# A change to a kernel

A Trainium2 kernel in raw Bass. Each change is traced through the code before it is run; then its result is given, and at the end why.

## The inputs

From the reference program:

~~~python
kernel_name = 'mk_conv_preact_d2_conv_nhwc64_81653b'
_drawn_inputs = setup_inputs
def setup_inputs(seed: int = 0):
    np.random.seed(seed)
    _w = jnp.asarray
    def _rec_inputs():
        import jax
        import jax.numpy as jnp
        _gk = jax.random.key(seed)
        x = -0.000125 + 0.9999 * jax.random.normal(jax.random.fold_in(_gk, 1), (8, 256, 256, 64), jnp.float32)
        return x
    x = _rec_inputs()
    def _L0_conv_setup():
        import jax, jax.numpy as jnp
        import numpy as np
        B, H, W, C = (8, 256, 256, 64)
        M1, M2 = (32, 32)
        SCALE = 1.0 / (C * C)
        def _compl_mul2d(inp, weights):
            return jnp.einsum('bxyi,ioxy->bxyo', inp, weights)
        key = jax.random.key(seed)
        ku, k1, k2, k3, k4 = jax.random.split(key, 5)
        u = jax.random.normal(ku, (B, H, W, C), dtype=jnp.float32)
        wshape = (C, C, M1, M2)
        w_pos_r = SCALE * jax.random.normal(k1, wshape, dtype=jnp.float32)
        w_pos_i = SCALE * jax.random.normal(k2, wshape, dtype=jnp.float32)
        w_neg_r = SCALE * jax.random.normal(k3, wshape, dtype=jnp.float32)
        w_neg_i = SCALE * jax.random.normal(k4, wshape, dtype=jnp.float32)
        return {'u': u, 'w_pos_r': w_pos_r, 'w_pos_i': w_pos_i, 'w_neg_r': w_neg_r, 'w_neg_i': w_neg_i}
    _L0_conv_all = _L0_conv_setup()
    _L0_conv_in = {k: v for k, v in _L0_conv_all.items() if k in ('w_pos_r', 'w_pos_i', 'w_neg_r', 'w_neg_i', )}
    del _L0_conv_all
    def _L1_conv_setup():
        import jax, jax.numpy as jnp
        import numpy as np
        from jax import lax
        N, H, W, C_IN = (16, 112, 112, 64)
        C_OUT, KSIZE, STRIDE, PAD = (64, 3, 1, 1)
        key = jax.random.key(seed)
        kx, kw = jax.random.split(key)
        x = jax.random.normal(kx, (N, H, W, C_IN), dtype=jnp.float32)
        fan_in = KSIZE * KSIZE * C_IN
        fan_out = KSIZE * KSIZE * C_OUT
        std = np.sqrt(2.0 / (fan_in + fan_out)).astype(np.float32)
        kernels = jax.random.normal(kw, (C_OUT, KSIZE, KSIZE, C_IN), dtype=jnp.float32) * std
        return {'x': x, 'kernels': kernels, 'mode': 0}
    _L1_conv_all = _L1_conv_setup()
    _L1_conv_in = {k: v for k, v in _L1_conv_all.items() if k in ('kernels', )}
    del _L1_conv_all
    return {
        "x": x,
        "L0_conv_w_pos_r": _L0_conv_in["w_pos_r"],
        "L0_conv_w_pos_i": _L0_conv_in["w_pos_i"],
        "L0_conv_w_neg_r": _L0_conv_in["w_neg_r"],
        "L0_conv_w_neg_i": _L0_conv_in["w_neg_i"],
        "L1_conv_kernels": _L1_conv_in["kernels"],
    }
def setup_inputs(seed=0):
    import zlib
    import numpy as np
    out = dict(_drawn_inputs(seed))
    spreads = {}
    factors = {'L0_conv_w_pos_r': 64.0,
     'L0_conv_w_pos_i': 64.0,
     'L0_conv_w_neg_r': 64.0,
     'L0_conv_w_neg_i': 64.0}
    for name, (base, spread) in spreads.items():
        noise = np.random.default_rng([zlib.crc32(name.encode()), seed]).standard_normal(out[name].shape)
        drawn = base * np.exp(spread * noise) if base else spread * noise
        out[name] = jnp.asarray(drawn.astype(out[name].dtype))
    for name, factor in factors.items():
        out[name] = (out[name] * factor).astype(out[name].dtype)
    return out
~~~

## The kernel

This version passes the check below. Parts that the changes do not touch are left out, as marked.

~~~python
import numpy as np
import concourse.bass as bass
from concourse import mybir
from contextlib import ExitStack
F32 = mybir.dt.float32
F32R = mybir.dt.float32r
F16 = mybir.dt.float16
ALU = mybir.AluOpType
ACT = mybir.ActivationFunctionType
AX = mybir.AxisListType
P = 128
B, H, W, C = 8, 256, 256, 64
NKX, NKY = 64, 32
NPIX = H * W
GRP = 2
NORM = float(GRP * NPIX)
EPS = 1e-5
RC = 16
CPI = H // RC
NCH = B * CPI
GIVEN = 1
KC = 4
MC = KC * NKY
WSCALE = 8192.0
CW = {}
# ... lines 26 to 30 left out
NCONST = _at
def constants():
    cst = np.zeros((P, NCONST), np.float64)
    def put(name, a):
        cst[:, CW[name][0]:CW[name][1]] = np.asarray(a).reshape(P, -1)
# ... lines 36 to 63 left out
class Chain:
    def __init__(self, eng, sem, before, steps):
        self.eng, self.sem, self.before, self.steps, self.n = eng, sem, before, steps, 0
    def __call__(self, ins):
        self.n += 1
        ins.then_inc(self.sem, 1)
        self.eng.wait_ge(self.sem, self.before + self.n)
    def end(self):
        assert self.n == self.steps, self.n
def program(nc, x, w_pos_r, w_pos_i, w_neg_r, w_neg_i, ker, cst_in, out):
    modes_x = nc.dram_tensor("modes_x", [B, P, NKX * NKY], F32, kind="Internal").ap()
    modes_o = nc.dram_tensor("modes_o", [3, B, NKX, NKY * C], F32, kind="Internal").ap()
    with ExitStack() as ctx:
        sb = lambda name, shape, dt=F32: ctx.enter_context(nc.sbuf_tensor(name, shape, dt))
        sem = lambda name: ctx.enter_context(nc.semaphore(name))
        ps = ctx.enter_context(nc.psum_tensor("ps", [P, 8, 512], F32))
# ... lines 80 to 91 left out
        with ExitStack() as ctx_am:
            room = ctx_am.enter_context(nc.sbuf_tensor("room", [P, 2 * C * MC], F32))
            w_first = [ctx_am.enter_context(nc.semaphore(f"w_in{u}")) for u in range(2)]
# ... lines 95 to 97 left out
def setup(nc, cst_in, ker, ps, cst, con, ones, halves, taps, w_sq, fi_hi, fi_lo):
    with ExitStack() as ctx:
        kw = ctx.enter_context(nc.sbuf_tensor("kw", [C, 9, 2, C], F32))
        w_part = ctx.enter_context(nc.sbuf_tensor("w_part", [P, 1], F32))
        w_junk = ctx.enter_context(nc.sbuf_tensor("w_junk", [P, 3 * 4 * C], F32))
        raw = ctx.enter_context(nc.sbuf_tensor("raw_taps", [P, 3, 4 * C], F32))
        sem = lambda name: ctx.enter_context(nc.semaphore(name))
# ... lines 105 to 108 left out
        def _(sync):
            sync.dma_start(cst[:, :], cst_in).then_inc(consts_in, 16)
            for r in range(2):
                sync.dma_start(kw[:, :, r, :], ker.rearrange("o y x i -> o (y x) i")).then_inc(kernels_in, 16)
        @block.tensor
        def _(pe):
            pe.wait_ge(consts_in, 16)
            pe.wait_ge(kernels_in, 32)
            ident64 = con("ident")[0:C, 0:C]
            for tap in range(9):
                last = nc.tensor.transpose(ps[:, tap // 8, (tap % 8) * C:(tap % 8 + 1) * C],
                                           kw[:, tap, :, :].rearrange("o r i -> o (r i)"), ident64)
            last.then_inc(turned, 1)
            pe.wait_ge(squared, 1)
            pe.wait_ge(filled, 2)
            nc.tensor.matmul(ps[:, 2, 0:1], halves[:, :], w_part[:, :], start=True, stop=True).then_inc(summed, 1)
        @block.vector
        def _(dve):
# ... lines 127 to 143 left out
            nc.vector.tensor_copy(part(0), raw[:, 0, :])
            nc.vector.tensor_copy(part(1), raw[:, 2, :]).then_inc(squared, 1)
            dve.wait_ge(squared, 2)
            nc.vector.tensor_tensor(raw[:, 0, :], raw[:, 0, :], raw[:, 2, :], ALU.add).then_inc(filled, 1)
# ... lines 148 to 158 left out
def weight_chunks(w_pair):
    return [w.rearrange("i o (m k) y -> m i o (k y)", k=KC) for w in w_pair]
def phase_a(nc, x, w_pos, modes_x, ps, con, con_in, ident, ones, mean0, dev0, room, w_first):
    NX = 8
    CB = 4
    CG = 16
    KB = 8
    NTR, NHG, NKB = C // CB, C // CG, NKY // KB
    FIRST = (0, 3)
    POOL_ADDS = (6, 9, 12, 15)
    DVE_ADDS = tuple(n for n in range(CPI) if n not in FIRST + POOL_ADDS)
    NDA, NPA = len(DVE_ADDS), len(POOL_ADDS)
    HDFT_AT = (1, 3, 6, 9)
    TURN_AT = (10, 11, 12, 13)
    SUMS_AT = 15
    RED_AT = 1
    x_v = x.rearrange("b (n r) (p j) c -> (b n) p r (j c)", r=RC, j=2)
    with ExitStack() as ctx:
        sb = lambda name, shape, dt=F32: ctx.enter_context(nc.sbuf_tensor(name, shape, dt))
        sem = lambda name: ctx.enter_context(nc.semaphore(name))
# ... lines 179 to 199 left out
        STATS = 6
# ... lines 201 to 204 left out
            def load(n, u):
                for half in (slice(0, RC // 2), slice(RC // 2, RC)):
                    sync.dma_start(xt[:, u, half, :], x_v[n][:, half]).then_inc(x_in[u], 16)
# ... lines 208 to 222 left out
        def _(pe):
            def over_h(b, q):
                pe.wait_ge(gh_even, b * (NTR // 2) + NTR // 2)
                pe.wait_ge(gh_odd, b * (NTR // 2) + NTR // 2)
                pe.wait_ge(xh_evac, b * NHG + (q + 1))
                pe.wait_ge(xc_ready, b + GIVEN)
                for n, (g, f) in enumerate(((0, 0), (0, 1), (1, 0), (1, 1))):
                    lo = 64 * g + 32 * f
                    last = nc.tensor.matmul(ps[:, 6 + q % 2, :], fh[:, g, f, :],
                                            gh[:, CG * q:CG * (q + 1), lo:lo + NKY], start=(n == 0), stop=(n == 3))
                last.then_inc(hdft_done, 1)
            def turn_modes(b, q):
                pe.wait_ge(xh_evac, b * NHG + (NHG + 2))
                pe.wait_ge(xc_evac, b * NKB + (q + 1))
                for i in range(KB // 2):
                    ky = KB * q + 2 * i
                    last = nc.tensor.transpose(ps[:, 2 + q % 2, i * P:(i + 1) * P],
                                               xh[:, ky:ky + 2, :].rearrange("p y c -> p (y c)"), ident)
                last.then_inc(mode_turned, 1)
            def sums(b):
                pe.wait_ge(xc_evac, b * NKB + (NKB + 2))
                pe.wait_ge(red_ready, b + 1 + GIVEN)
                nc.tensor.matmul(ps[:, 6, 0:1], red4[:, :, :, :].rearrange("p a g e -> p (a g e)"),
                                 ones[:, 0:1], start=True, stop=True)
                nc.tensor.matmul(ps[:, 6, 1:2], con("pair_re"), xc[:, 0, 0:1],
                                 start=True, stop=True).then_inc(sums_done, 1)
            def rest(b, n):
                if n in HDFT_AT:
                    over_h(b, HDFT_AT.index(n))
                if n in TURN_AT:
                    turn_modes(b, TURN_AT.index(n))
                if n == SUMS_AT:
                    sums(b)
            def image(b, first=False):
                for n in range(CPI):
                    pe.wait_ge(x_in[n % NX], (b * (CPI // NX) + n // NX) * 32 + 32)
                    pe.wait_ge(dft_evac, b * CPI + (n + 1))
                    for j in range(2):
                        for g in range(2):
                            last = nc.tensor.matmul(ps[64 * g:64 * g + 64, n % 2, :], fw[:, j, :],
                                                    xt[:, n % NX, 8 * g:8 * g + 8, C * j:C * j + C],
                                                    start=(j == 0), stop=(j == 1))
                    last.then_inc(dft_done, 1)
                    if not first:
                        rest(b - 1, n)
                pe.wait_ge(dft_evac, b * CPI + (CPI + 2))
                for q in range(NTR):
                    if q >= 4:
                        pe.wait_ge((gh_even, gh_odd)[q % 2], b * (NTR // 2) + ((q - 4) // 2 + 1))
                    for i in range(CB):
                        last = nc.tensor.transpose(ps[:, 2 + q % 4, i * P:(i + 1) * P], gw[:, CB * q + i, :], ident)
                    last.then_inc(turned, 1)
# ... lines 275 to 280 left out
        def _(act):
            def take_modes(b, q):
                if q == 0:
                    act.wait_ge(xc_stored, b * 16 + 16)
                act.wait_ge(mode_turned, b * NKB + (q + 1) + GIVEN)
                bank = ps[:, 2 + q % 2, :].rearrange("p (y f k) -> p f k y", y=KB // 2, f=2)
                for f in range(2):
                    for e in range(2):
                        last = nc.scalar.activation(xc[C * f:C * f + C, :, KB * q + e:KB * (q + 1):2],
                                                    bank[C * e:C * e + C, f, :, :], ACT.Copy)
                last.then_inc(xc_evac, 1)
            def image(b, first=False):
                for n in range(CPI):
                    act.wait_ge(x_in[n % NX], (b * (CPI // NX) + n // NX) * 32 + 32)
                    if n in FIRST:
                        act.wait_ge(acc_summed[FIRST.index(n)], b + GIVEN)
                        to = acc[:, FIRST.index(n), :]
                    elif n in POOL_ADDS:
                        act.wait_ge(sq_pool_added, b * NPA + POOL_ADDS.index(n) + GIVEN)
                        to = sq[:, 2, :]
                    else:
                        k = DVE_ADDS.index(n)
                        act.wait_ge(sq_added, b * NDA + max(k - 1, 0) + GIVEN)
                        to = sq[:, k % 2, :]
                    nc.scalar.activation(to, xt[:, n % NX, :, :].rearrange("p r e -> p (r e)"),
                                         ACT.Square).then_inc(sq_done, 1)
                    if not first and n - 1 in TURN_AT:
                        take_modes(b - 1, TURN_AT.index(n - 1))
                act.wait_ge(hdft_done, b * NHG + GIVEN)
                for q in range(0, NTR, 2):
                    act.wait_ge(turned, b * NTR + (q + 1) + GIVEN)
                    nc.scalar.activation(gh[:, CB * q:CB * (q + 1), :].rearrange("p c k -> p (c k)"),
                                         ps[:, 2 + q % 4, :], ACT.Copy).then_inc(gh_even, 1)
# ... lines 314 to 320 left out
            def add(b, n):
                if n in DVE_ADDS:
                    k = DVE_ADDS.index(n)
                    dve.wait_ge(sq_done, b * CPI + (n + 1))
                    dve.wait_ge(sq_added, b * NDA + k + GIVEN)
                    nc.vector.tensor_tensor(acc[:, 0, :], acc[:, 0, :], sq[:, k % 2, :], ALU.add).then_inc(sq_added, 1)
            def reduce(b, i):
                if i == 0:
                    dve.wait_ge(sq_added, b * NDA + NDA + GIVEN)
                    dve.wait_ge(red_ready, b + GIVEN)
                else:
                    dve.wait_ge(sq_pool_added, b * NPA + NPA + GIVEN)
                nc.vector.tensor_reduce(red[:, i, :], acc[:, i, :].rearrange("p (m g e) -> p g m e", g=C // GRP, e=GRP),
                                        AX.XY, ALU.add).then_inc(acc_summed[i], 1)
            def group(b):
                for i in range(2):
                    dve.wait_ge(acc_summed[i], b + 1 + GIVEN)
                dve.wait_ge(sums_done, b + GIVEN)
                for a in range(2):
                    part = lambda i: red[:, i, :].unsqueeze(2).broadcast_to([P, C // GRP, GRP])
                    last = nc.vector.tensor_tensor(red4[:, a, :, :], part(0), part(1), ALU.add)
                last.then_inc(red_ready, 1)
            def take_h(b, q):
                if q == 0:
                    dve.wait_ge(mode_turned, b * NKB + GIVEN)
                dve.wait_ge(hdft_done, b * NHG + (q + 1) + GIVEN)
                nc.vector.tensor_copy(xh[:, :, CG * q:CG * (q + 1)],
                                      ps[:, 6 + q % 2, :].rearrange("p (c y) -> p y c", c=CG)).then_inc(xh_evac, 1)
# ... lines 349 to 359 left out
            def rest(b, n):
                if n == RED_AT:
                    reduce(b, 1)
                    group(b)
                if n - 1 in HDFT_AT:
                    take_h(b, HDFT_AT.index(n - 1))
            def image(b, first=False):
                dve.wait_ge(turned, b * NTR + GIVEN)
                for n in range(CPI):
                    dve.wait_ge(dft_done, b * CPI + (n + 1))
                    nc.vector.tensor_copy(gw[:, :, 8 * n:8 * n + 8],
                                          ps[:, n % 2, :].rearrange("p (r c) -> p c r", c=C)).then_inc(dft_evac, 1)
                    if 1 <= n < CPI - 1:
                        add(b, n - 1)
                    if not first:
                        rest(b - 1, n)
                dve.wait_ge(hdft_done, b * NHG + GIVEN)
                for q in range(1, NTR, 2):
                    dve.wait_ge(turned, b * NTR + (q + 1) + GIVEN)
                    nc.vector.tensor_copy(gh[:, CB * q:CB * (q + 1), :].rearrange("p c k -> p (c k)"),
                                          ps[:, 2 + q % 4, :]).then_inc(gh_odd, 1)
                add(b, CPI - 2)
                if not first:
                    stats(b - 1)
                reduce(b, 0)
# ... lines 385 to 397 left out
            def adds(b):
                for k, n in enumerate(POOL_ADDS):
                    pool.wait_ge(sq_done, b * CPI + (n + 1))
                    pool.wait_ge(sq_pool_added, b * NPA + k + GIVEN)
                    nc.gpsimd.tensor_tensor(acc[:, 1, :], acc[:, 1, :], sq[:, 2, :], ALU.add).then_inc(sq_pool_added, 1)
            def store(b):
                pool.wait_ge(xc_ready, b + 1 + GIVEN)
                pool.dma_start(modes_x[b], xc[:, :, :].rearrange("p k y -> p (k y)")).then_inc(xc_stored, 16)
# ... lines 406 to 412 left out
def phase_m(nc, w_pos, w_neg, modes_x, modes_o, ps, con, con_in, dev0, room, w_first):
    NM = NKX // KC
    NW = 4
    TQ = 4
    KT = NKY // TQ
    with ExitStack() as ctx:
        sb = lambda name, shape, dt=F32: ctx.enter_context(nc.sbuf_tensor(name, shape, dt))
        sem = lambda name: ctx.enter_context(nc.semaphore(name))
# ... lines 421 to 437 left out
        HALF = NM // 2
        @block.sync
        def _(sync):
            def load_w(sign, m_half, u):
                for ri in range(2):
                    sync.dma_start(wt(u)[C * ri:C * ri + C, :, :], w_v[sign][ri][m_half]).then_inc(w_in[u], 16)
            def load_x(m, u):
                sync.dma_start(xs[:, u, :, :], xs_v[m]).then_inc(xs_in[u], 16)
            def multiplied(n):
                sync.wait_ge(o_done, n * KC + (KC + GIVEN))
# ... lines 448 to 524 left out
def phase_b(nc, x, out, modes_x, modes_o, ps, con, con_in, ident, ones, halves, taps, w_sq, mean0, dev0, fi_hi, fi_lo):
    RB = 8
    NB = H // RB
    BB = 4
    NIT = NB // BB
    OB = 2
    NY = H // 4
    RING = 16
    ZW = W + 2
    PH = P
    PARTS = (2, 3, 0, 1)
    NP = len(PARTS)
    NV = NP - 1
    NOT = NKY // 8
    NTB = C // 4
    NF = 3
    Y0, S0, CV = 0, 2, 4
    x_v = x.rearrange("b (n r) (p j) c -> b n p j r c", r=RC, j=2)
    out_v = out.rearrange("b (n r) (p j) c -> b n p r (j c)", r=RB, j=2)
    with ExitStack() as ctx:
        sb = lambda name, shape, dt=F32: ctx.enter_context(nc.sbuf_tensor(name, shape, dt))
        sem = lambda name: ctx.enter_context(nc.semaphore(name))
# ... lines 547 to 555 left out
        zh = sb("b_zh", [P, RING, NP, PH], F16)
        zl = sb("b_zl", [P, RING, NP, PH], F16)
        wh = sb("b_wh", [P, NP, 4, C], F16)
        wl = sb("b_wl", [P, NP, 4, C], F16)
        next_wh = sb("b_next_wh", [P, NP, 4, C], F16)
        next_wl = sb("b_next_wl", [P, NP, 4, C], F16)
        wc = sb("b_wc", [P, 2, C])
        m1 = sb("b_m1", [P, RB * C])
        diag = sb("b_diag", [P, C])
        seed = sb("b_seed", [1, OB, 8])
        mrow = sb("b_mrow", [P, C])
        next_mrow = sb("b_next_mrow", [P, C])
        ob = sb("b_ob", [P, OB, RB, 2 * C])
        col = {n: sc[:, i:i + 1] for i, n in enumerate(
            ("a_rest", "a_ky0", "a_mirror", "a_dc", "part", "dc", "mean", "mean_d", "var", "sd", "sigma", "rstd",
             "w1", "w2", "fro", "froot", "f", "inv_f", "sigma_f", "neg_inv_f", "next_rstd", "next_inv_f", "next_neg_inv_f"))}
        om_in, xm_in = sem("om_in"), sem("xm_in")
        x_in = [sem(f"bx_in{u}") for u in range(2)]
        oc_turned, oc_evac = sem("oc_turned"), sem("oc_evac")
        part_ready, group_done, var_ready, sd_ready = map(sem, ("part_ready", "group_done", "b_var_ready", "sd_ready"))
        sig_done, fro_ready, froot_ready = map(sem, ("sig_done", "fro_ready", "froot_ready"))
        mean_ready, mrow_done, om_fixed, next_ready = map(sem, ("mean_ready", "mrow_done", "om_fixed", "next_ready"))
        f_ready, next_wh_ready = sem("f_ready"), sem("next_wh_ready")
        rstd_ready, scale_ready, wh_ready, wl_ready = map(sem, ("rstd_ready", "scale_ready", "wh_ready", "wl_ready"))
        t_done, t_hi, t_lo, ts_ready = map(sem, ("t_done", "t_hi", "t_lo", "ts_ready"))
        y_done, y_evac, v_sum, v_diff = map(sem, ("y_done", "y_evac", "v_sum", "v_diff"))
        m1_evac, m1_ready = sem("m1_evac"), sem("m1_ready")
        z_hi, z_lo, conv_done, out_evac = map(sem, ("z_hi", "z_lo", "conv_done", "out_evac"))
        out_stored = [sem(f"out_stored{u}") for u in range(OB)]
        bstep, cleared = sem("bstep"), sem("cleared")
        block = ctx.enter_context(nc.Block())
        YG = 8
        YE = 2
        SLOT = 4
        CG = NP + 1
        STEPS = 36
        y_order = lambda last: [[n for n in (2 * kk + 3, 2 * kk + 4) if not (last and n >= 2 * BB)] for kk in range(BB)]
        t_banks_of = lambda bn: 6 if isinstance(bn, int) and bn == 0 else 2
        T_AT = {(kk, i): [5 * kk + i + 1] for kk in range(BB - 1) for i in range(-1, NP)}
        T_AT[BB - 2, NP - 1].append(NTB - 1)
        @block.sync
        def _(sync):
            def load_x(b, n, u):
                for j in range(2):
                    sync.dma_start(xt[:, u, j, :, :], x_v[b, n][:, j]).then_inc(x_in[u], 16)
            def body(b, it, last=False, more=True):
                for kk in range(BB):
                    if kk % 2 == 0 and not (last and not more):
                        sync.wait_ge(y_done, b * NY + it * (2 * BB) + (2 * kk + 4 + YG))
                        if last:
                            load_x(b + 1, kk // 2, kk // 2)
                        else:
                            load_x(b, it * 2 + (kk // 2 + 2), kk // 2)
                    sync.wait_ge(out_evac, b * (NV * NB) + it * (NV * BB) + NV * (kk + 1) + NV)
                    sync.dma_start(out_v[b, it * BB + kk], ob[:, kk % OB, :, :]).then_inc(out_stored[kk % OB], 16)
            def image(b, more=True):
                with sync.Fori(0, NIT - 1) as it:
                    body(b, it)
                body(b, NIT - 1, last=True, more=more)
# ... lines 615 to 625 left out
        def _(pe):
            def turn_modes(bn, q):
                if q == 0:
                    pe.wait_ge(om_in, bn * 64 + 64)
                    pe.wait_ge(t_lo, bn * NTB + GIVEN)
                if q >= 2:
                    pe.wait_ge(oc_evac, bn * NOT + (q - 1))
                for i in range(4):
                    ky = 8 * q + 2 * i
                    last = nc.tensor.transpose(ps[:, S0 + q % 2, i * P:(i + 1) * P],
                                               om[:, 0, ky:ky + 2, :].rearrange("p y c -> p (y c)"), ident)
                last.then_inc(oc_turned, 1)
            def group_sums(bn):
                pe.wait_ge(part_ready, bn + 1 + GIVEN)
                nc.tensor.matmul(ps[:, S0, 0:1], con("pair_all"), col["part"], start=True, stop=True)
                nc.tensor.matmul(ps[:, S0, 1:2], con("pair_re"), col["dc"], start=True, stop=True).then_inc(group_done, 1)
            def norm_sums(bn):
                pe.wait_ge(var_ready, bn + 1)
                nc.tensor.matmul(ps[:, S0, 2:3], halves[:, :], col["var"], start=True, stop=True).then_inc(sig_done, 1)
                pe.wait_ge(mean_ready, bn + 1)
                nc.tensor.matmul(ps[:, S0 + 1, 0:C], ones[:, :], diag[:, :], start=True, stop=True).then_inc(mrow_done, 1)
            def t_bank(bn, q):
                if q == 0:
                    pe.wait_ge(om_fixed, bn + 1)
                    pe.wait_ge(fro_ready, bn + 1)
                if q >= t_banks_of(bn):
                    pe.wait_ge(t_lo, bn * NTB + (q - t_banks_of(bn) + 1) + GIVEN)
                for i in range(2):
                    for half in range(2):
                        c = 2 * q + i + half * (C // 2)
                        last = nc.tensor.matmul(ps[64 * half:64 * half + 64, S0 + q % t_banks_of(bn), i * H:(i + 1) * H],
                                                om[:, :, :, c].rearrange("p f y -> p (f y)"), con("eh"),
                                                start=True, stop=True)
                last.then_inc(t_done, 1)
            def y_bank(b, it, n):
                u = (n // 4) % 2
                if n % 4 == 0:
                    pe.wait_ge(x_in[u], b * (CPI // 2 * 32) + it * 32 + (n // 8 * 32 + 32))
                pe.wait_ge(ts_ready, b * NB + it * BB + (n // 2 + 1) + GIVEN)
                pe.wait_ge(y_evac, b * NY + it * (2 * BB) + (n + 1))
                bank = Y0 + n % 2
                for k in range(2):
                    r = (n % 4) * 4 + 2 * k
                    for jj in range(2):
                        j = 1 - jj
                        nc.tensor.matmul(ps[:, bank, k * W + jj * P:k * W + (jj + 1) * P],
                                         xt[:, u, j, r:r + 2, :].rearrange("p r c -> p (r c)"), ident, is_transpose=True,
                                         start=(k == 0 and jj == 0), stop=False, skip_group_check=True)
                for k in range(2):
                    r = (n % 2) * 4 + 2 * k
                    for f in (fi_hi, fi_lo):
                        last = nc.tensor.matmul(ps[:, bank, k * W:(k + 1) * W],
                                                ts[:, (n // 2) % 4, r:r + 2, :].rearrange("p r c -> p (r c)"), f[:, :],
                                                start=False, stop=(f is fi_lo and k == 1), skip_group_check=True)
                last.then_inc(y_done, 1)
            def product(b, it, kk, i, first_block, last_block):
                blocks = b * NB + it * BB + kk
                if i == 0:
                    pe.wait_ge(z_lo, b * NY + it * (2 * BB) + (2 * kk + (2 if last_block else 3)) + SLOT)
                    if first_block:
                        pe.wait_ge(wh_ready, b + 1)
                        pe.wait_ge(wl_ready, b + 1)
                    pe.wait_ge(m1_evac, blocks + GIVEN)
                else:
                    pe.wait_ge(out_evac, blocks * NV + i)
                pairs = range(4 * kk - (0 if first_block else 1), 4 * kk + (4 if last_block else 5))
                pairs = sorted(pairs, key=lambda q: not 4 * kk <= q < 4 * kk + 4)
                part = PARTS[i]
                n, total = 0, 3 * len(pairs)
                for z, w in ((zh, wh), (zl, wh), (zh, wl)):
                    for pair in pairs:
                        row = 2 * pair - 1 - RB * kk
                        q0, q1 = max(0, -row), min(4, RB - row)
                        last = nc.tensor.matmul(
                            ps[:, CV + i, (row + q0) * C:(row + q1) * C],
                            z[:, pair % RING, part, :],
                            w[:, part, q0:q1, :].rearrange("p q o -> p (q o)"),
                            start=(n == 0), stop=(n == total - 1), skip_group_check=True)
                        n += 1
                last.then_inc(conv_done, 1)
            def body(b, it, number=None, more=True):
                last = number == NIT - 1
                for kk, banks in enumerate(y_order(last)):
                    for n in banks:
                        y_bank(b, it, n)
                    at = (number, kk) if more else None
                    for i in range(-1, NP):
                        if i >= 0:
                            product(b, it, kk, i, number == 0 and kk == 0, last and kk == BB - 1)
                        if i == 1:
                            if at in ((0, 2), (0, 3)):
                                turn_modes(b + 1, 2 * kk - 4)
                                turn_modes(b + 1, 2 * kk - 3)
                            if at == (2, 0):
                                group_sums(b + 1)
                            if at == (2, 1):
                                norm_sums(b + 1)
                        if last and more:
                            for q in T_AT.get((kk, i), ()):
                                t_bank(b + 1, q)
                            if kk == BB - 1:
                                for n in {1: (0, 1), 2: (2,)}.get(i, ()):
                                    y_bank(b + 1, 0, n)
            def image(b, more=True):
                body(b, 0, 0, more)
                body(b, 1, 1, more)
                body(b, 2, 2, more)
                with pe.Fori(3, NIT - 1) as it:
                    body(b, it)
                body(b, NIT - 1, NIT - 1, more)
            for q in range(NOT):
                turn_modes(0, q)
            group_sums(0)
            norm_sums(0)
            for q in range(NTB):
                t_bank(0, q)
            for n in range(NF):
                y_bank(0, 0, n)
            with pe.Fori(0, B - 1) as b:
                image(b)
            image(B - 1, more=False)
        def z_slot(t, n):
            return t[:, (2 * n) % RING:(2 * n) % RING + 2, :, :].rearrange("p k v e -> p (k v e)")
        def v_slot(n):
            return vb[:, n % 4, :, :, :].rearrange("p k v e -> p (k v e)")
        @block.scalar
        def _(act):
            def load_om(bn):
                act.wait_ge(t_done, bn * NTB + GIVEN)
                for form in range(2):
                    for ri in range(2):
                        act.dma_start(om[NKX * ri:NKX * ri + NKX, form, :, :].rearrange("p y o -> p (y o)"),
                                      modes_o[form + ri, bn]).then_inc(om_in, 16)
            def load_xm(bn):
                act.wait_ge(part_ready, bn + GIVEN)
                act.dma_start(xm[:, :, :].rearrange("p k y -> p (k y)"), modes_x[bn]).then_inc(xm_in, 16)
            def take_modes(bn, q):
                if q == 0:
                    act.wait_ge(part_ready, bn + GIVEN)
                act.wait_ge(oc_turned, bn * NOT + (q + 1))
                bank = ps[:, S0 + q % 2, :].rearrange("p (y f k) -> p f k y", y=4, f=2)
                for f in range(2):
                    last = nc.scalar.activation(oc[C * f:C * f + C, :, 8 * q:8 * q + 8:2], bank[0:C, f, :, :], ACT.Copy)
                for f in range(2):
                    last = nc.scalar.activation(oc[C * f:C * f + C, :, 8 * q + 1:8 * q + 8:2], bank[C:P, f, :, :], ACT.Copy)
                last.then_inc(oc_evac, 1)
            def roots(bn):
                act.wait_ge(var_ready, bn + 1)
                nc.scalar.activation(col["sd"], col["var"], ACT.Sqrt).then_inc(sd_ready, 1)
                act.wait_ge(fro_ready, bn + 1)
                nc.scalar.activation(col["froot"], col["fro"], ACT.Sqrt).then_inc(froot_ready, 1)
            def high_weights(bn):
                act.wait_ge(f_ready, bn + 1)
                if not isinstance(bn, int):
                    act.wait_ge(wh_ready, bn)
                nc.scalar.activation(next_wh[:, :, :, :], taps[:, :, :, :], ACT.Copy, scale=col["f"]).then_inc(next_wh_ready, 1)
            def t_high(bn, q):
# ... lines 783 to 791 left out
                last.then_inc(t_hi, 1)
            def rows(b, it, m):
                act.wait_ge(y_done, b * NY + it * (2 * BB) + (2 * m + 2))
                nc.scalar.activation(ts[:, m % 4, :, :], th[:, bass.ds(it * (BB * RB) + m * RB, RB), :].bitcast(F32), ACT.Copy)\
                    .then_inc(ts_ready, 1)
            def first_rows(bn, m):
                if m == 0:
                    act.wait_ge(t_lo, bn * NTB + NTB + GIVEN)
                rows(bn, 0, m)
            def take_y(b, it, n):
                act.wait_ge(y_done, b * NY + it * (2 * BB) + (n + 1 + YG))
                for s in (v_sum, v_diff):
                    act.wait_ge(s, b * NY + it * (2 * BB) + (n - 1 + SLOT))
                nc.scalar.activation(yb[:, n % 2, :, 1:1 + W], ps[:, Y0 + n % 2, :].rearrange("p (k w) -> p k w", k=2),
                                     ACT.Copy, scale=col["rstd"]).then_inc(y_evac, 1)
            def high(b, it, n, blocks):
                for s in (v_sum, v_diff):
                    act.wait_ge(s, b * NY + it * (2 * BB) + (n + 1 + SLOT))
                act.wait_ge(conv_done, blocks * NP + CG)
                nc.scalar.activation(z_slot(zh, n), v_slot(n), ACT.Copy).then_inc(z_hi, 1)
            def take_m1(b, it, kk):
                act.wait_ge(conv_done, b * (NP * NB) + it * (NP * BB) + (NP * kk + 1) + CG)
                act.wait_ge(out_evac, b * (NV * NB) + it * (NV * BB) + NV * kk + 1)
                nc.scalar.activation(m1[:, :], ps[:, CV, :], ACT.Copy, scale=col["inv_f"]).then_inc(m1_evac, 1)
            def low_weights(b):
                act.wait_ge(next_ready, b + 1)
                act.wait_ge(conv_done, b * (NP * NB) + CG)
                nc.scalar.activation(wl[:, :, :, :], next_wl[:, :, :, :], ACT.Copy).then_inc(wl_ready, 1)
            def body(b, it, number=None, more=True):
                last = number == NIT - 1
                for kk, banks in enumerate(y_order(last)):
                    t_banks = lambda i: T_AT.get((kk, i), ()) if last and more else ()
                    blocks = b * NB + it * BB + (kk - 1)
                    if number == 0 and kk == 0:
                        low_weights(b)
                    if not (last and kk + 3 >= BB):
                        rows(b, it, kk + 3)
                    for n in banks:
                        take_y(b, it, n)
                    for q in t_banks(-1):
                        t_high(b + 1, q)
                    if number == 0 and kk == 0:
                        act.wait_ge(scale_ready, b + 1)
                    take_m1(b, it, kk)
                    for n in banks[:1]:
                        high(b, it, n, blocks)
                    for q in t_banks(0):
                        t_high(b + 1, q)
                    for n in banks[1:]:
                        high(b, it, n, blocks)
                    for i in range(1, NP):
                        for q in t_banks(i):
                            t_high(b + 1, q)
                    if last and more and kk == BB - 1:
                        first_rows(b + 1, 0)
                        act.wait_ge(rstd_ready, b + 2)
                        take_y(b + 1, 0, 0)
                        first_rows(b + 1, 1)
                        take_y(b + 1, 0, 1)
                        high(b + 1, 0, 0, blocks - 1)
                        take_y(b + 1, 0, 2)
                        high(b + 1, 0, 1, blocks - 1)
                        first_rows(b + 1, 2)
                        high(b + 1, 0, 2, blocks - 1)
                    at = (number, kk) if more else None
                    if at == (0, 0):
                        load_om(b + 1)
                    if at == (0, 1):
                        load_xm(b + 1)
                    if at in ((0, 2), (0, 3)):
                        take_modes(b + 1, 2 * kk - 4)
                        take_modes(b + 1, 2 * kk - 3)
                    if at == (2, 2):
                        roots(b + 1)
                    if at == (NIT - 1, 0):
                        high_weights(b + 1)
            def image(b, more=True):
                body(b, 0, 0, more)
                body(b, 1, 1, more)
                body(b, 2, 2, more)
                with act.Fori(3, NIT - 1) as it:
                    body(b, it)
                body(b, NIT - 1, NIT - 1, more)
# ... lines 875 to 893 left out
        def _(dve):
            v = nc.vector
            def terms_rest(bn, step):
                dve.wait_ge(oc_evac, bn * NOT + NOT)
                dve.wait_ge(xm_in, bn * 16 + 16)
                step(v.tensor_tensor(col["dc"], oc[:, 0, 0:1], xm[:, 0, 0:1], ALU.add))
                step(v.scalar_tensor_tensor(xm[:, :, 1:], xm[:, :, 1:], 2.0, oc[:, :, 1:], ALU.mult, ALU.add))
            def sum_rest(bn, step):
                step(v.scalar_tensor_tensor(xm[:, :, 1:], xm[:, :, 1:], 1.0, oc[:, :, 1:], ALU.mult, ALU.mult,
                                            accum_out=col["a_rest"]))
# ... lines 904 to 913 left out
                step(v.scalar_tensor_tensor(col["part"], col["a_rest"], 2.0, col["w2"], ALU.mult, ALU.add))
                v.memset(sc[:, 47:48], 0.0).then_inc(part_ready, 1)
            def moments(bn, step):
                dve.wait_ge(group_done, bn + 1)
                step(v.tensor_scalar(col["mean_d"], ps[:, S0, 1:2], 1.0 / NORM, None, ALU.mult))
                step(v.tensor_tensor(col["mean"], col["mean_d"], mean0[:, bass.ds(bn, 1)], ALU.add))
                step(v.scalar_tensor_tensor(col["w1"], ps[:, S0, 0:1], 1.0 / NPIX, dev0[:, bass.ds(bn, 1)], ALU.mult, ALU.add))
                step(v.tensor_tensor(col["w2"], col["mean_d"], col["mean_d"], ALU.mult))
                step(v.scalar_tensor_tensor(col["w1"], col["w1"], 1.0 / NORM, col["w2"], ALU.mult, ALU.subtract))
                step(v.tensor_scalar(col["var"], col["w1"], 0.0, EPS, ALU.max, ALU.add))
                v.tensor_scalar(diag[:, :], con("diag_top"), col["mean"], None, ALU.mult).then_inc(mean_ready, 1)
                v.memset(sc[:, 47:48], 0.0).then_inc(var_ready, 1)
            def fix_modes(bn, step):
                dve.wait_ge(mrow_done, bn + 1)
                dve.wait_ge(bstep, step.before + step.n)
                step(v.tensor_copy(next_mrow[:, :], ps[:, S0 + 1, 0:C]))
                step(v.scalar_tensor_tensor(om[0:1, 0, 0, :], next_mrow[0:1, :], float(-NPIX), om[0:1, 0, 0, :], ALU.mult, ALU.add))
# ... lines 931 to 950 left out
            def weights(bn, step):
                if not isinstance(bn, int):
                    dve.wait_ge(wl_ready, bn)
                flat = lambda t: t[:, :, :, :].rearrange("p a q o -> p (a q o)")
                dve.wait_ge(next_wh_ready, bn + 1)
                step(v.scalar_tensor_tensor(flat(next_wl), flat(taps), col["f"], flat(next_wh), ALU.mult, ALU.subtract))
# ... lines 957 to 973 left out
            def t_low(bn, q):
                dve.wait_ge(t_hi, bn * NTB + (q + 1))
                for half in range(2):
                    c = 2 * q + half * (C // 2)
                    mine, other = slice(64 * half, 64 * half + 64), slice(64 * (1 - half), 64 * (1 - half) + 64)
                    last = v.tensor_tensor(th[other, :, c:c + 2],
                                           ps[mine, S0 + q % t_banks_of(bn), :].rearrange("p (c h) -> p h c", c=2),
                                           th[mine, :, c:c + 2].bitcast(F32), ALU.subtract)
                last.then_inc(t_lo, 1)
            def switch_rstd(bn):
                dve.wait_ge(next_ready, bn + 1)
                dve.wait_ge(y_evac, bn * NY + YE)
                v.tensor_copy(col["rstd"], col["next_rstd"]).then_inc(rstd_ready, 1)
            def switch_weights(b):
                dve.wait_ge(next_ready, b + 1)
                dve.wait_ge(conv_done, b * (NP * NB) + CG)
                v.tensor_copy(wh[:, :, :, :].rearrange("p a q o -> p (a q o)"),
                              next_wh[:, :, :, :].rearrange("p a q o -> p (a q o)")).then_inc(wh_ready, 1)
            def switch_scales(b):
                dve.wait_ge(out_evac, b * (NV * NB) + NV)
                v.tensor_copy(col["inv_f"], col["next_inv_f"])
                v.tensor_copy(col["neg_inv_f"], col["next_neg_inv_f"])
                v.tensor_copy(mrow[:, :], next_mrow[:, :]).then_inc(scale_ready, 1)
                dve.wait_ge(scale_ready, b + 1)
            def sums(b, it, n):
                dve.wait_ge(y_evac, b * NY + it * (2 * BB) + (n + 1 + YE))
                dve.wait_ge(z_lo, b * NY + it * (2 * BB) + (n + 1))
                even, odd = yb[:, n % 2, :, 1 + PH:1 + W], yb[:, n % 2, :, 1:1 + PH]
                v.tensor_tensor(vb[:, n % 4, :, 2, :], even, odd, ALU.add)
                v.tensor_tensor(vb[:, n % 4, :, 3, :], even, odd, ALU.subtract).then_inc(v_sum, 1)
            def low(b, it, n):
                dve.wait_ge(z_hi, b * NY + it * (2 * BB) + (n + 1))
                v.tensor_tensor(z_slot(zl, n), v_slot(n), z_slot(zh, n), ALU.subtract).then_inc(z_lo, 1)
            def take(b, it, kk, i):
                blocks = b * NB + it * BB + kk
                dve.wait_ge(conv_done, blocks * NP + (i + 1) + CG)
                bank = ps[:, CV + i, :].rearrange("p (r o) -> p r o", o=C)
                start = m1[:, :].rearrange("p (r o) -> p r o", o=C)
                even, odd = ob[:, kk % OB, :, 0:C], ob[:, kk % OB, :, C:2 * C]
                if i == 1:
                    dve.wait_ge(out_stored[kk % OB], (b * (NB // OB) + it * (BB // OB) + kk // OB) * 16 + 16)
                    dve.wait_ge(m1_ready, blocks + 1)
                    v.scalar_tensor_tensor(even, bank, col["inv_f"], start, ALU.mult, ALU.add)
                    v.scalar_tensor_tensor(odd, bank, col["neg_inv_f"], start, ALU.mult, ALU.add).then_inc(out_evac, 1)
                else:
                    dve.wait_ge(out_evac, blocks * NV + NV + 1)
                    side, scale = ((even, col["inv_f"]), (odd, col["neg_inv_f"]))[i - 2]
                    v.scalar_tensor_tensor(side, bank, scale, side, ALU.mult, ALU.add).then_inc(out_evac, 1)
            def body(b, it, number=None, step=None, after_image=True):
                last = number == NIT - 1
                for kk, banks in enumerate(y_order(last)):
                    t_banks = lambda i: T_AT.get((kk, i), ()) if last and step else ()
                    new_image = number == 0 and kk == 0
                    before = (b - 1, NIT - 1, BB - 1) if new_image else (b, it - 1 if kk == 0 else it, (kk - 1) % BB)
                    if new_image:
                        switch_weights(b)
                        if after_image:
                            take(*before, 1)
                    if after_image or not new_image:
                        take(*before, 2)
                    if last and step and kk == BB - 1:
                        switch_rstd(b + 1)
                        sums(b + 1, 0, 0)
                        sums(b + 1, 0, 1)
                    for n in banks[:1]:
                        sums(b, it, n)
                    if after_image or not new_image:
                        take(*before, 3)
                    if new_image:
                        switch_scales(b)
                    for n in banks[1:]:
                        sums(b, it, n)
                    if last and step and kk == BB - 1:
                        low(b + 1, 0, 0)
                        sums(b + 1, 0, 2)
                        low(b + 1, 0, 1)
                        low(b + 1, 0, 2)
                    for q in t_banks(-1):
                        t_low(b + 1, q)
                    for n in banks[:1]:
                        low(b, it, n)
                    for q in t_banks(0):
                        t_low(b + 1, q)
                    for n in banks[1:]:
                        low(b, it, n)
                    for i in range(1, NP):
                        for q in t_banks(i):
                            t_low(b + 1, q)
                        if i == 1 and not (last and kk == BB - 1):
                            take(b, it, kk, 1)
                    at = (number, kk) if step else None
                    for when, piece in (((0, 3), terms_rest), ((1, 1), sum_rest), ((1, 3), sum_ky0), ((2, 0), moments),
                                        ((2, 1), fix_modes), ((2, 3), scales), ((NIT - 1, 1), weights),
                                        ((NIT - 1, 2), centre)):
                        if at == when:
                            piece(b + 1, step)
            def image(b, more=True, after_image=True):
                step = Chain(dve, bstep, (b + 1) * STEPS, STEPS) if more else None
                body(b, 0, 0, step, after_image)
                body(b, 1, 1, step)
                body(b, 2, 2, step)
                with dve.Fori(3, NIT - 1) as it:
                    body(b, it)
                body(b, NIT - 1, NIT - 1, step)
# ... lines 1078 to 1100 left out
        def _(pool):
            def diffs(b, it, n):
                pool.wait_ge(y_evac, b * NY + it * (2 * BB) + (n + 1 + YE))
                pool.wait_ge(z_lo, b * NY + it * (2 * BB) + (n + 1))
                cols = yb[:, n % 2, :, :].rearrange("p k (g e) -> p k g e", g=2)
                nc.gpsimd.tensor_tensor(vb[:, n % 4, :, 0:2, :], cols[:, :, :, 0:PH], cols[:, :, :, 1:1 + PH], ALU.subtract)\
                    .then_inc(v_diff, 1)
            def add_mean(b, it, kk):
                pool.wait_ge(m1_evac, b * NB + it * BB + (kk + 1) + GIVEN)
                rows = m1[:, :].rearrange("p (r o) -> p r o", o=C)
                nc.gpsimd.tensor_tensor(rows, rows, mrow[:, :].unsqueeze(1).broadcast_to([P, RB, C]), ALU.add)\
                    .then_inc(m1_ready, 1)
            def body(b, it, first=False, last=False, more=True):
                for kk, banks in enumerate(y_order(last)):
                    for n in banks:
                        diffs(b, it, n)
                    if first and kk == 0:
                        pool.wait_ge(scale_ready, b + 1)
                    add_mean(b, it, kk)
                if last and more:
                    for n in range(NF):
                        diffs(b + 1, 0, n)
            def image(b, more=True):
                body(b, 0, first=True)
                with pool.Fori(1, NIT - 1) as it:
                    body(b, it)
                body(b, NIT - 1, last=True, more=more)
# ... lines 1128 to 1132 left out
_INS = ["x", "L0_conv_w_pos_r", "L0_conv_w_pos_i", "L0_conv_w_neg_r", "L0_conv_w_neg_i", "L1_conv_kernels"]
def kernel(**inputs):
# ... lines 1135 to 1141 left out
    for name, a in arrays.items():
        args.append(nc.dram_tensor(name, a.shape, mybir.dt.from_np(a.dtype), kind="ExternalInput").ap())
    out = nc.dram_tensor("out", (B, H, W, C), F32, kind="ExternalOutput").ap()
# ... lines 1145 to 1148 left out
~~~

## The check

Each version is built for the chip and then run in the instruction-level simulator with its race detector on. The run must end, and the outputs must be finite and agree with the reference within bounds. A version can fail by a data race, a semaphore race, a deadlock, NaN or inf, wrong values, a read of memory that it has not written, or a refusal by the build. The simulator fills memory that was never written with NaN and refuses most reads of bytes that still belong to an earlier tile. The race detector takes semaphore waits and drains, with what follows from them, as order. Queue order serves between TensorE's matmuls and transposes, except in the row-tile case below; on another engine it does not order a compute instruction's write after an earlier compute instruction's read, whatever the distance. It also counts as data races, when nothing orders them, two engines on one PSUM bank and 32-partition quadrant, reads included; two matmuls from different row tiles of one tiling mode into one bank and quadrant; and two Pool instructions in which different Q7 cores both read or both write the same 16 partitions, the cores being counted from each operand's start partition. A wait on an engine's compute instruction covers its earlier compute instructions. Most reads of SBUF or PSUM bytes last written under another tensor's name are refused, padding included.

## Change 1, to the kernel above

~~~diff
--- before.py
+++ after.py
@@ -581,6 +581,7 @@
         y_done, y_evac, v_sum, v_diff = map(sem, ("y_done", "y_evac", "v_sum", "v_diff"))
         m1_evac, m1_ready = sem("m1_evac"), sem("m1_ready")
         z_hi, z_lo, conv_done, out_evac = map(sem, ("z_hi", "z_lo", "conv_done", "out_evac"))
+        half_done = sem("half_done")
         out_stored = [sem(f"out_stored{u}") for u in range(OB)]
         bstep, cleared = sem("bstep"), sem("cleared")
         block = ctx.enter_context(nc.Block())
@@ -678,31 +679,39 @@
                                                 ts[:, (n // 2) % 4, r:r + 2, :].rearrange("p r c -> p (r c)"), f[:, :],
                                                 start=False, stop=(f is fi_lo and k == 1), skip_group_check=True)
                 last.then_inc(y_done, 1)
-            def product(b, it, kk, i, first_block, last_block):
+            def half_products(b, it, kk, i, swap, first_block, last_block):
                 blocks = b * NB + it * BB + kk
-                if i == 0:
-                    pe.wait_ge(z_lo, b * NY + it * (2 * BB) + (2 * kk + (2 if last_block else 3)) + SLOT)
-                    if first_block:
-                        pe.wait_ge(wh_ready, b + 1)
-                        pe.wait_ge(wl_ready, b + 1)
-                    pe.wait_ge(m1_evac, blocks + GIVEN)
+                if swap == 0:
+                    if i == 0:
+                        pe.wait_ge(z_lo, b * NY + it * (2 * BB) + (2 * kk + (2 if last_block else 3)) + SLOT)
+                        if first_block:
+                            pe.wait_ge(wh_ready, b + 1)
+                            pe.wait_ge(wl_ready, b + 1)
+                        pe.wait_ge(m1_evac, blocks + GIVEN)
+                    pe.wait_ge(out_evac, blocks * NV + (i + 1))
                 else:
-                    pe.wait_ge(out_evac, blocks * NV + i)
-                pairs = range(4 * kk - (0 if first_block else 1), 4 * kk + (4 if last_block else 5))
-                pairs = sorted(pairs, key=lambda q: not 4 * kk <= q < 4 * kk + 4)
-                part = PARTS[i]
-                n, total = 0, 3 * len(pairs)
-                for z, w in ((zh, wh), (zl, wh), (zh, wl)):
-                    for pair in pairs:
-                        row = 2 * pair - 1 - RB * kk
-                        q0, q1 = max(0, -row), min(4, RB - row)
-                        last = nc.tensor.matmul(
-                            ps[:, CV + i, (row + q0) * C:(row + q1) * C],
-                            z[:, pair % RING, part, :],
-                            w[:, part, q0:q1, :].rearrange("p q o -> p (q o)"),
-                            start=(n == 0), stop=(n == total - 1), skip_group_check=True)
-                        n += 1
-                last.then_inc(conv_done, 1)
+                    pe.wait_ge(half_done, blocks * 4 + (i + 2))
+                upper = [(4 * kk + d, q0, q1) for d, q0, q1 in ((1, 0, 3), (2, 0, 3), (3, 0, 3), (0, 1, 3), (4, 0, 1))
+                         if not (last_block and d == 4)]
+                lower = [(4 * kk + d, q0, q1) for d, q0, q1 in ((0, 1, 4), (1, 1, 4), (2, 1, 4), (3, 1, 3), (-1, 3, 4))
+                         if not (first_block and d == -1)]
+                def tile(rows, side, pair, q0, q1, z, w, begins, ends):
+                    row = 2 * pair - 1 - RB * kk
+                    part = PARTS[side]
+                    mm = nc.tensor.matmul(
+                        ps[:, CV + side, (row + q0) * C:(row + q1) * C],
+                        z[rows, pair % RING, part, :],
+                        w[rows, part, q0:q1, :].rearrange("p q o -> p (q o)"),
+                        start=begins and swap == 0, stop=ends and swap == 1, skip_group_check=True)
+                    if ends:
+                        mm.then_inc(conv_done if swap else half_done, 1)
+                top, bottom = slice(0, C), slice(C, P)
+                streams = ((bottom, lower, i), (top, upper, i + 1)) if swap else ((top, upper, i), (bottom, lower, i + 1))
+                for n, (z, w) in enumerate(((zh, wh), (zl, wh), (zh, wl))):
+                    for k in range(5):
+                        for rows, list_, side in streams:
+                            if k < len(list_):
+                                tile(rows, side, *list_[k], z, w, n == 0 and k == 0, n == 2 and k == len(list_) - 1)
             def body(b, it, number=None, more=True):
                 last = number == NIT - 1
                 for kk, banks in enumerate(y_order(last)):
@@ -711,7 +720,7 @@
                     at = (number, kk) if more else None
                     for i in range(-1, NP):
                         if i >= 0:
-                            product(b, it, kk, i, number == 0 and kk == 0, last and kk == BB - 1)
+                            half_products(b, it, kk, (i % 2) * 2, i // 2, number == 0 and kk == 0, last and kk == BB - 1)
                         if i == 1:
                             if at in ((0, 2), (0, 3)):
                                 turn_modes(b + 1, 2 * kk - 4)
@@ -724,7 +733,7 @@
                             for q in T_AT.get((kk, i), ()):
                                 t_bank(b + 1, q)
                             if kk == BB - 1:
-                                for n in {1: (0, 1), 2: (2,)}.get(i, ()):
+                                for n in {2: (0, 1), 3: (2,)}.get(i, ()):
                                     y_bank(b + 1, 0, n)
             def image(b, more=True):
                 body(b, 0, 0, more)
@@ -1032,12 +1041,13 @@
                     if after_image or not new_image:
                         take(*before, 2)
                     if last and step and kk == BB - 1:
+                        take(*before, 3)
                         switch_rstd(b + 1)
                         sums(b + 1, 0, 0)
                         sums(b + 1, 0, 1)
                     for n in banks[:1]:
                         sums(b, it, n)
-                    if after_image or not new_image:
+                    if (after_image or not new_image) and not (last and step and kk == BB - 1):
                         take(*before, 3)
                     if new_image:
                         switch_scales(b)
~~~

### Trace

1. Diff in order.
 - Hunk 1 adds semaphore `half_done`.
 - Hunk 2 replaces `product` by `half_products`. K=64 matmuls on partitions 0-63 (`top`) or 64-127 (`bottom`) of `zh`, `zl`, `wh`, `wl` go to banks `CV + side`. The waits on `out_evac`, `m1_evac`, `z_lo` and the increments of `conv_done` change.
 - Hunk 3 calls it with `(i % 2) * 2, i // 2`.
 - Hunk 4 moves `y_bank(b + 1, 0, n)` from i = 1, 2 to i = 2, 3.
 - Hunk 5 moves `take(*before, 3)` ahead of `switch_rstd` in the last block.

2. Call sequence. i = 0, 1, 2, 3 gives (i, swap) = (0,0), (2,0), (0,1), (2,1). Banks are 4+5, 6+7, 4+5, 6+7. With swap 0, `top` goes to the even side and `bottom` to the odd one. With swap 1 they change over. Each bank gets both halves once.

3. Are the tap slices right? `row = 2 * pair - 1 - RB * kk`.
 - Upper: d=1 has row 1, q 0..2, outputs 1-3. d=2 gives 3-5, d=3 gives 5-7. d=0 has row -1, q 1..2, outputs 0-1. d=4 has row 7, q 0, output 7.
 - Lower: d=0 gives 0-2, d=1 gives 2-4, d=2 gives 4-6. d=3 has row 5, q 1..2, outputs 6-7. d=-1 has row -3, q 3, output 0.
 - The transpose uses `"p r c -> p (r c)"`, so partitions 0-63 hold row 2·pair and 64-127 hold row 2·pair+1. A 3-tap kernel on the first reaches q 0..2 and on the second q 1..3. The dropped blocks should be zeros in `taps`, whose fill in `setup` is left out. The geometry of the printed lines agrees with that.

4. Do the flags accumulate properly? `start=begins and swap == 0` is true only for each bank's first matmul. The Trainium skill's page on PSUM says that clears the bits of the whole bank in the written quadrants, and later matmuls without it overwrite where clear and add where set. Swap 0 opens each bank once and swap 1 adds. One open group per bank, so nothing is lost.

5. Row tiles. The skill's PSUM page says two TensorE writes from different row tiles of one tiling mode into one bank and quadrant at the same time collide. Inside one call the two streams have different banks. Between (0,0) and (0,1), banks 4 and 5 change row tile. The wait is `half_done >= blocks * 4 + 2`. Swap 0 adds two per call, four per block. At block 0 the (0,0) call brings 2 and the (2,0) call 4; at block 5 the needed values are 22 and 24. So (0,1) follows both streams of (0,0), and (2,1) follows both of (2,0). Unequal list lengths do no harm here, because both ends are awaited. Next block's swap 0 must follow the evacuation of each bank, taken up next.

6. Evacuation waits. `take` with i=2 waits for `blocks * NV + NV + 1` after take 1 of the same block, so `out_evac` begins at NV=3. `out_evac >= blocks*3 + 1` is therefore take 1 of the previous block (bank 5), and `+3` is take 3 (banks 6 and 7). Bank 4 has `m1_evac >= blocks + GIVEN`. All four banks are covered.

7. Consumers of `conv_done`. `take_m1` waits for `(NP * kk + 1) + CG` and reads `ps[:, CV, :]`; `take` i waits for `(i + 1) + CG` and reads bank `CV + i`. So the increments of one block must come in side order 0, 1, 2, 3. They are made at `n == 2 and k == len(list_) - 1`.
 - Middle block: both lists have 5 entries. With swap 1 the streams are `((bottom, lower, i), (top, upper, i + 1))`, so at k=4 side 0 increments and then side 1. In order.
 - First block: d=-1 is filtered, lower has 4. Side 0 ends at k=3, side 1 at k=4. In order.
 - Last block (`last and kk == BB - 1`): d=4 is filtered, upper has 4, lower has 5. At n=2, k=3: bottom issues its lower entry (3,1,3) into bank 4 without an increment, then top issues its fourth upper entry into bank 5 with `ends` true, and `conv_done` goes up by 1. At k=4, bottom issues (-1,3,4) into bank 4, columns 0 to 63, with `ends`, and the count reaches 2. The order is side 1, then side 0.

8. Does anything else hold ACT back there? For kk=3, it=7, `y_order(last)` gives no banks, `rows` is skipped, and `T_AT` has no kk=3 key. `take_m1` waits for `conv_done` at +1 and for `out_evac` at `NV * kk + 1`, the latter being a take of block kk-1. Neither covers the matmul at k=4, which is issued after the increment that meets the wait. So the ACT read of bank 4 on all quadrants and the TensorE write into it have no order. The same swap of order hits banks 6 and 7: +3 comes from side 3 while side 2's last matmul is still to come, and `take(*before, 2)` in the next image reads bank 6 on +3. For that take, `switch_weights` first waits for `conv_done` at `b * (NP * NB) + CG`, the full count, so it is ordered. In the final image too the takes of the tail are in left-out lines. Bank 4 remains open: `take_m1` runs at the end of every image.

9. Deadlock before that point? At an ordinary block, (0,1) needs (2,0), which needs take 3 of the previous block. DVE reaches it after `sums` of the first bank, fed by `take_y`, which ACT issues before `take_m1`. In the last iteration, `t_bank` at (kk,1) is q=5kk+2 and needs `t_lo` of 5kk, whose `t_high` also precedes `take_m1`. No cycle.

10. Hunks 4 and 5. In the last block DVE now does `take(*before, 3)` before `switch_rstd` and `sums(b + 1, 0, 0)`, so the PE passes (2,0) before it needs anything from the new `y_bank`. `take_m1` is met at i=2 before `y_bank(b + 1, 0, 0)` waits on `first_rows`. `out_evac` keeps its order 1, 2, 3. No stall.

11. Operands: start partitions 0 and 64, K=64, M=128, N at most 192 within one bank, F16 both. Legal, and written by the same `zh`, `zl`, `wh`, `wl` code as before.

12. Weighing. Addressing, flags, row-tile order and progress all hold. The one fault is the increment order in the last block: `take_m1` is released by side 1 while a bottom-row matmul still writes bank 4. It is structural, present on every schedule at the end of image 0. Wrong values could follow, but the detector should meet the unordered pair first. The forecast is a data race on PSUM bank 4.

Verdict before the run: it fails with a data race (chance of passing: 4 in 100).

### Result

The version failed with a data race.

~~~text
PsumBankConflict: PSUM bank conflict (core 0): Activation READ(ps) and the earlier PE WRITE(ps) both use PSUM bank 4, partitions 0-31, and nothing orders them: the earlier instruction is PE instruction #7823 and engine Activation is only synchronized with PE instructions through #7822.
Prior Instruction I-6274 :  PE Matmult out=[dt.float32@ps_set+2048:[[4096, 128], [1, 64]]] in=[dt.float16@b_wl_set+66240:[[1024, 64], [1, 64]], dt.float16@b_zh_set+530176:[[8192, 64], [1, 128]]] start_tensor_calc=False stop_tensor_calc=True tile_size=(64, 128) tile_position=(64, 0)  update:S[conv_done]++1
Current Instruction I-10367 : ACT Activation wait:S[out_evac]>=R[Activation_tmp_10364] out=[dt.float32@b_m1_set:[[512, 128], [1, 512]]] in=[dt.float32@ps_set+2048:[[4096, 128], [1, 512]], 0, dt.float32@b_sc_set+17:[[48, 128], [1, 1]], 0] func=ActivationFunctionType.Copy  update:S[m1_evac]++1
~~~

## Trying a fix

Steps 7 and 8 found this: PE #7823 is the `b_zh`/`b_wl` matmul with K=64 at tile (64, 0) into bank 4, while `take_m1`, writing `b_m1`, is synchronized only through #7822. Each bank's last matmul must signal in side order.

~~~diff
--- before.py
+++ after.py
@@ -711,6 +711,7 @@
                     for k in range(5):
                         for rows, list_, side in streams:
-                            if k < len(list_):
-                                tile(rows, side, *list_[k], z, w, n == 0 and k == 0, n == 2 and k == len(list_) - 1)
+                            at = k - (5 - len(list_))
+                            if at >= 0:
+                                tile(rows, side, *list_[at], z, w, n == 0 and at == 0, n == 2 and k == 4)
             def body(b, it, number=None, more=True):
                 last = number == NIT - 1
~~~

A list of four entries now starts at k=1, and both streams end at k=4. With swap 1, `bottom` signals side `i` before `top` signals side `i + 1`, in first, middle and last blocks alike. The `start` flag follows the list's own index, so each bank still opens once. The totals of `half_done` and `conv_done` stay the same. What remains is a second fault hidden by the first, perhaps at the image boundary or in the left-out tail. Chance of passing: 86 in 100.

The patched version passed the check.

The pass confirms that ending both streams at k=4, bottom first under swap 1, orders the bank-4 read after its last write; the patched version was not run on a chip. The patch cures the fault and adds no wait. It gives up no paired slot: the four-entry list now leaves k=0 unpaired instead of k=4. The waits of `take_m1` and `take` 2 could be raised to the later count instead; that was not tried. No hunk was tested alone.

## Why change 1 failed

The readers take each count of `conv_done` as one particular bank, so the increments must come in bank order; that rule is in the code. Before the change, `product` finished one side before the next began, whatever the length of `pairs`. A chip would be exposed too: by the Trainium skill's PSUM page, overlapping accesses raise `PSUM_COLLISION` and can return wrong data, and a too-early read misses the last product.

The trace in hindsight. The forecast was right. Step 7 decided it by running both list lengths to k=3 and k=4, and step 8 by checking both waits of `take_m1`; both hold. The result settles that bank 4 is the pair met first. Step 8's second exposure, bank 6 counted by side 3, is ordered between images by `switch_weights`. For the final image it rests on left-out lines, and the increment order of the patched version removes it. Step 1 overstates the edit: the waits on `m1_evac` and `z_lo` keep their counts and still stand before the first call of a block. Step 3 leaned on the left-out fill of `taps`; the patched version keeps the same tap slices and passes, so that doubt closes.

To carry over. When interleaved matmul streams share one counting semaphore and its readers take each count as a particular bank, list the order of the increments for every boundary case in which one stream is shorter, not just for the middle block.
